# A change to a kernel

A Trainium2 kernel in raw Bass. Each change is traced through the code before it is run; then its result is given, and at the end why.

## The inputs

The reference program's inputs, by name, type and shape:

~~~text
x: float32 [2, 256, 256]
ctx_1024: float32 [2, 4096, 256]
mask_BxS2_bk0: bool [2, 4096]
mask_BxS2_ik0: int32 [2, 4096]
L0_xattn_Wq: float32 [256, 256]
L0_xattn_bq: float32 [256]
L0_xattn_Wk: float32 [256, 256]
L0_xattn_bk: float32 [256]
L0_xattn_Wv: float32 [256, 256]
L0_xattn_bv: float32 [256]
L0_xattn_Wo: float32 [256, 256]
L0_xattn_bo: float32 [256]
L0_attn_scale1: float32 [256]
L0_attn_scale2: float32 [256]
L0_attn_gamma: float32 [256]
L0_attn_qkv_w: float32 [768, 256]
L0_attn_proj_w: float32 [256, 256]
L0_attn_proj_b: float32 [256]
L0_attn_conv1_w: float32 [512, 256]
L0_attn_conv1_b: float32 [512]
L0_attn_conv2_w: float32 [256, 512]
L0_attn_conv2_b: float32 [256]
L0_ffn_w1_w: float32 [1024, 256]
L0_ffn_w1_s: float32 [1024]
L0_ffn_w2_w: float32 [1024, 256]
L0_ffn_w2_s: float32 [1024]
L0_ffn_h1_w: float32 [1024, 1024]
L0_ffn_h1_s: float32 [1024]
L0_ffn_h2_w: float32 [1024, 1024]
L0_ffn_h2_s: float32 [1024]
L0_ffn_w3_w: float32 [256, 1024]
L0_ffn_w3_s: float32 [256]
L1_xattn_Wq: float32 [256, 256]
L1_xattn_bq: float32 [256]
L1_xattn_Wk: float32 [256, 256]
L1_xattn_bk: float32 [256]
L1_xattn_Wv: float32 [256, 256]
L1_xattn_bv: float32 [256]
L1_attn_Wq: float32 [256, 256]
L1_attn_Wk: float32 [256, 256]
L1_attn_Wv: float32 [256, 256]
L1_attn_gamma: float32 [1]
L1_ffn_gate_w: float32 [8, 256]
L1_ffn_w_gate: float32 [8, 128, 256]
L1_ffn_w_up: float32 [8, 128, 256]
L1_ffn_w_down: float32 [8, 256, 128]
L2_xattn_Wq: float32 [256, 256]
L2_xattn_bq: float32 [256]
L2_xattn_Wk: float32 [256, 256]
L2_xattn_bk: float32 [256]
L2_xattn_Wv: float32 [256, 256]
L2_xattn_bv: float32 [256]
L2_attn_W_k: float32 [256, 256]
L2_attn_W_v: float32 [256, 256]
L2_attn_W_o: float32 [256, 256]
L2_ffn_router_w: float32 [256, 8]
L2_ffn_router_b: float32 [8]
L2_ffn_routed_w1: float32 [8, 256, 128]
L2_ffn_routed_w3: float32 [8, 256, 128]
L2_ffn_routed_w2: float32 [8, 128, 256]
L2_ffn_shared_w1: float32 [2, 256, 128]
L2_ffn_shared_w3: float32 [2, 256, 128]
L2_ffn_shared_w2: float32 [2, 128, 256]
L3_xattn_q_w: float32 [256, 256]
L3_xattn_q_b: float32 [256]
L3_xattn_k_w: float32 [256, 256]
L3_xattn_k_b: float32 [256]
L3_xattn_v_w: float32 [256, 256]
L3_xattn_v_b: float32 [256]
L3_attn_Wq: float32 [256, 256]
L3_attn_Wk: float32 [256, 256]
L3_attn_Wv: float32 [512, 256]
L3_attn_Wg: float32 [512, 256]
L3_attn_Wo: float32 [256, 512]
L3_attn_gnorm_w: float32 [128]
L3_ffn_wq: float32 [256, 256]
L3_ffn_bq: float32 [256]
L3_ffn_wk: float32 [256, 256]
L3_ffn_bk: float32 [256]
L3_ffn_wv: float32 [256, 256]
L3_ffn_bv: float32 [256]
L3_ffn_wo: float32 [256, 256]
L3_ffn_bo: float32 [256]
L3_ffn_ln1_g: float32 [256]
L3_ffn_ln1_b: float32 [256]
L3_ffn_ln2_g: float32 [256]
L3_ffn_ln2_b: float32 [256]
L3_ffn_wr: float32 [256, 8]
L3_ffn_w1: float32 [8, 256, 1024]
L3_ffn_b1: float32 [8, 1024]
L3_ffn_w2: float32 [8, 1024, 256]
L3_ffn_b2: float32 [8, 256]
~~~

## The kernel

This version passes the check below. Parts that the changes do not touch are left out, as marked.

~~~python
import itertools
from contextlib import ExitStack
import numpy as np
import concourse.bass as bass
from concourse import mybir
ALU = mybir.AluOpType
ACT = mybir.ActivationFunctionType
F32 = mybir.dt.float32
BF16 = mybir.dt.bfloat16
U8 = mybir.dt.uint8
I32 = mybir.dt.int32
AX = mybir.AxisListType.X
T = 512
# ... lines 14 to 17 left out
PACK = {
    "c": [("ident", 128), ("triu", 128), ("iota8", 32), ("ones", 128)],
    "s0": [("Wq", 512), ("Wk", 512), ("Wv", 512), ("Wo", 512), ("bq", 2), ("bk", 2), ("bv", 2), ("bo", 256)],
    "s1": [("qkv", 1536), ("proj", 512), ("conv1", 1024), ("conv2", 1024), ("s1", 2), ("s2", 2),
           ("gamma", 256), ("pb", 256), ("c1b", 4), ("c2b", 256), ("bd16", 128)],
    "s2": [("w1", 2048), ("w2", 2048), ("w3", 2048), ("w1s", 8), ("w2s", 8), ("h1s", 8), ("h2s", 8), ("w3s", 256)],
    "s2h": [(f"h{i}", 1024) for i in range(16)],
    "s3": [("Wq", 512), ("Wk", 512), ("Wv", 512), ("bq", 2), ("bk", 2), ("bv", 256)],
    "s4": [("Wq", 512), ("Wk", 512), ("Wv", 512), ("gamma", 1)],
    "s5": [("gate", 16), ("esel", 1024)] + [(f"{k}{e}", 256) for e in range(8) for k in ("g", "u", "d")],
    "s6": [("Wq", 512), ("Wk", 512), ("Wv", 512), ("bq", 2), ("bk", 2), ("bv", 256)],
# ... lines 29 to 35 stand in the diff
            ("g1", 2), ("b1n", 2), ("g2", 256), ("b2n", 256), ("wr", 16), ("b1", 64), ("b2", 256), ("dsel", 128),
            ("iota", 128)],
    "s11e": [(f"{k}{e}", 2048) for e in range(8) for k in ("w1_", "w2_")],
}
def places():
    at, where, span = 0, {}, {}
    for stage, entries in PACK.items():
        start = at
        for name, cols in entries:
            where[stage, name] = (at - start, cols)
# ... lines 46 to 48 left out
WHERE, SPAN, TOTAL = places()
class Silent:
    def then_inc(self, *a):
        return self
    def op(self, *a, **k):
        return self
    wait_ge = dma_start = matmul = transpose = activation = copy = mul = op
    tensor_scalar = tensor_tensor = tensor_copy = tensor_reduce = reciprocal = op
    memset = bn_stats = bn_aggr = scalar_tensor_tensor = op
class Program:
    def __init__(self, name, e, semaphore, at):
        self.name, self.e, self.semaphore, self.at = name, e, semaphore, at
        self.count, self.seen, self.latest = {}, {}, None
    def inc(self, what, *point, by=1):
        what = f"{self.name}_{what}"
        self.count[what] = self.count.get(what, 0) + by
        assert self.at.get(point, (what,))[0] == what, point
        self.latest = self.at[point] = (what, self.count[what])
        return self.semaphore(what), by
    def lands(self, what, *point):
        return self.inc(what, *point, by=16)
    def end(self, stage):
        self.at["end", self.name, stage] = self.latest
    def wait_ge(self, *points):
        need = {}
        for p in points:
            if p is None:
                continue
            what, value = self.at.get(p, (None, 0))
            assert what or type(self.e) is Silent, p
            if value > max(self.seen.get(what, 0), need.get(what, 0)):
                need[what] = value
        for what, value in need.items():
            self.seen[what] = value
            self.e.wait_ge(self.semaphore(what), value)
    def wait_last(self):
        what, value = self.latest
# ... lines 86 to 88 left out
class Banks:
    def __init__(self, has):
        self.has, self.busy, self.rings = has, {}, []
    def ring(self, *slots):
        self.rings.append(Ring(self, slots))
        return self.rings[-1]
# ... lines 95 to 98 left out
    def of(self, *use):
        return self.has.get(use, (0, 1))
class Ring:
    def __init__(self, banks, slots):
        self.banks, self.slots, self.i = banks, slots, 0
    def take(self, use, *gone):
        slot = self.slots[self.i % len(self.slots)]
        self.i += 1
        before = [p for b in slot for p in self.banks.busy.get(b, ())]
        for b in slot:
            self.banks.busy[b] = gone
        assert self.banks.has.setdefault(use, slot) == slot, use
        return slot[0], before
def mm(te, o, pairs, first=True, final=True):
    n = len(pairs)
    for k, (l, r) in enumerate(pairs):
        last = te.matmul(o, l, r, start=first and k == 0, stop=final and k == n - 1, skip_group_check=True)
    return last
def mat(a, kt):
    return a.rearrange("p (k o) -> p k o", k=kt)
def tok(i):
    return slice(i * 128, i * 128 + 128)
def up8(a):
    return a.unsqueeze(2).to_broadcast([128, 4, 8])
def perceiver(nc, pack, x_in, ctx_n, ctx_t, mask0, mask1, rows9, out):
    with ExitStack() as ctx:
        def sb(name, shape, dt=F32):
            return ctx.enter_context(nc.sbuf_tensor(name, shape, dt))
        PS = ctx.enter_context(nc.psum_tensor("PS", [128, 8, 512], F32))
        CT = sb("CT", [128, 2, 8192])
        CN = sb("CN", [128, 64, 256])
        X = sb("X", [128, 4, 256])
        H = sb("H", [128, 4, 256])
        HT = sb("HT", [128, 2, 512])
        CST = sb("CST", [128, SPAN["c"][1]])
        SM = sb("SM", [128, 1200])
        AR = sb("AR", [128, 15640])
        CNf = CN[:].rearrange("p a b -> p (a b)")
        CTf = CT[:].rearrange("p a b -> p (a b)")
        Hf = H[:].rearrange("p a b -> p (a b)")
# ... lines 139 to 143 left out
        def view(base, off, *shape):
            n = int(np.prod(shape))
            a = base[:, off:off + n]
            if len(shape) == 2:
                a = a.rearrange("p (a b) -> p a b", b=shape[1])
            if len(shape) == 3:
                a = a.rearrange("p (a b c) -> p a b c", b=shape[1], c=shape[2])
            if len(shape) == 4:
                a = a.rearrange("p (a b c d) -> p a b c d", b=shape[1], c=shape[2], d=shape[3])
            return a
# ... lines 154 to 156 left out
        def sm(*shape):
            n = int(np.prod(shape))
            a = view(SM, sm_at[0], *shape)
            sm_at[0] += n
            assert sm_at[0] < 1150
            return a
        def placed(stage, base, off, first=None, end=None):
# ... lines 164 to 168 left out
            got = {}
# ... lines 170 to 178 left out
        banks = Banks(has)
        PB = banks.ring((0,), (1,), (2,), (3,), (4,), (5,))
        def bank(*use):
            return PS[:, banks.of(*use)[0], :]
# ... lines 183 to 196 left out
        def norm_dve(dv, s, src, dst, mv, rs, *points, name="h"):
            ve = dv.e
            dv.wait_ge(*points)
# ... lines 200 to 206 left out
        def stats_dve(dv, s, src, st, mv, i, name, *points):
            dv.wait_ge(*points)
            dv.e.bn_stats(st[:, i, :], src[:, i, :]).then_inc(*dv.inc("norm", name + "_st", s, i))
            dv.wait_ge((name + "_st", s, i))
            dv.e.bn_aggr(mv[:, i, :], st[:, i, :]).then_inc(*dv.inc("norm", name + "_mv", s, i))
        def norm_act(ac, s, rs, name="h"):
# ... lines 213 to 218 left out
        def rms_act(ac, s, name, src, junk, ss, rs, *points):
            for i in range(4):
                ac.wait_ge(*points[i])
                ac.e.activation(junk[:, i, :], src[:, i, :], ACT.Square, accum_out=ss[:, i:i + 1]).then_inc(
# ... lines 223 to 225 left out
        def rms_dve(dv, s, name, src, dst, ss, rs):
# ... lines 227 to 231 left out
            for i in range(4):
                dv.wait_ge((name + "_rs", s))
                ve.tensor_scalar(dst[:, i, :], src[:, i, :], rs[:, i:i + 1], None, ALU.mult).then_inc(
                    *dv.inc("norm", name, s, i))
        def turn_pe(pe, s, name, src, rows, gone):
            for i in range(4):
                b, before = PB.take((name, s, i), *gone(i))
                pe.wait_ge(*before, (rows, s, i), ("cst",))
                pe.e.transpose(PS[:, b, 0:128], src[:, i, 0:128], ident)
                pe.e.transpose(PS[:, b, 128:256], src[:, i, 128:256], ident).then_inc(
                    *pe.inc("turned", name + "_ps", s, i))
        def turn_out(pr, s, name, dst, which):
            for i in range(which, 4, 2):
                pr.wait_ge((name + "_ps", s, i))
                copy = pr.e.copy if which else pr.e.tensor_copy
                copy(dst[:, :, tok(i)], bank(name, s, i)[:, 0:256].rearrange("p (k t) -> p k t", k=2)).then_inc(
                    *pr.inc("turn", name, s, i))
        def turn_all(pe, s, name, src, rows):
            turn_pe(pe, s, name, src, rows, lambda i: [(name, s, i)])
        def add_row_pool(pl, s, row, *points):
            for i in range(4):
                pl.wait_ge(*points)
                pl.e.tensor_tensor(X[:, i, :], X[:, i, :], row, ALU.add).then_inc(*pl.inc("row", "row", s, i))
        def add_x_dve(dv, s, i, use, *points):
            dv.wait_ge(*points)
            dv.e.tensor_tensor(X[:, i, :], bank(*use)[:, 0:256], X[:, i, :], ALU.add).then_inc(*dv.inc("x", "x", s, i))
# ... lines 258 to 268 stand in the diff
        md9 = nc.dram_tensor("mask_row", (2, KEYS), BF16, kind="Internal").ap()
        KEY_JOBS = [(b, m, c) for b in range(2) for m in range(2) for c in range(8)]
        JOBS = {}
# ... lines 272 to 278 stand in the diff
                upto[kind] += 1
        assert upto == {"k": 32, "v": 32}, upto
        def job_halves(kind, n):
            if kind == "k":
                b2, m, c = KEY_JOBS[n]
                s0 = b2 * KEYS + c * 512
                return [(slice(0, 512), [(Wk9[:, kt, tok(m)], CT[:, kt, s0:s0 + 512])], kt == 0, kt == 1)
# ... lines 286 to 310 stand in the diff
                ac.wait_ge(("job_ps", kind, n), ("stored", kind, n - 2) if n > 1 else ("v_ones",))
                ac.e.copy(v[:, :, :, 0:16], ps.rearrange("p (y h r) -> p y h r", y=2, r=16)).then_inc(
                    *ac.inc("keys", "job", kind, n))
        def jobs_act(ac, jobs):
            for kind, n in jobs:
                job_act(ac, kind, n)
# ... lines 317 to 323 stand in the diff
            pl.wait_last()
            ge.tensor_tensor(r, r, p[:, 0, :], ALU.subtract).then_inc(*pl.inc("split", "rest", 9, n))
            pl.wait_last()
            ge.tensor_copy(p[:, 1, :], r).then_inc(*pl.inc("split", "p1", 9, n))
            pl.wait_last()
            ge.tensor_tensor(p[:, 2, :], r, p[:, 1, :], ALU.subtract).then_inc(*pl.inc("split", "p2", 9, n))
# ... lines 330 to 337 left out
        def jobs_pool(pl, place, *points):
            for kind, n in JOBS[place]:
                if kind == "k":
                    pl.wait_ge(*points)
                job_pool(pl, kind, n)
        def job_sp(sp, kind, n):
            if kind == "k":
                b2, m, c = KEY_JOBS[n]
                sp.wait_ge(("p2", 9, n))
                sp.e.dma_start(kd9[:, b2, m * 128:m * 128 + 128, c * 512:c * 512 + 512].rearrange("s p t -> p s t"),
                               KP9[n % 2]).then_inc(*sp.lands(f"k_out{n % 2}", "stored", kind, n))
            else:
                sp.wait_ge(("job", kind, n))
                sp.e.dma_start(vd9[:, n // 16, n % 16, :], VS9[n % 2]).then_inc(
                    *sp.lands(f"v_out{n % 2}", "stored", kind, n))
        def jobs_sp(sp, *places):
            for place in places:
                for kind, n in JOBS[place]:
                    job_sp(sp, kind, n)
# ... lines 357 to 398 left out
        def xattn(s, W, scale, places, masked):
            sm_begin()
            rs_n, st, mv = sm(4), sm(4, 6), sm(4, 2)
            Wq, Wk, Wv = (mat(W[k], 2) for k in ("Wq", "Wk", "Wv"))
# ... lines 403 to 405 left out
            OT, CX = HT, Hf.rearrange("p (k t) -> p k t", k=2)
# ... lines 407 to 411 left out
            def pe_part(pe):
# ... lines 413 to 451 left out
                src, Wf, ready = OT, Wv, [("ot", s, i) for i in range(4)]
                if project:
# ... lines 454 to 458 left out
                    src, Wf, ready = CX, mat(W["Wo"], 2), [("cx", s, m) for m in range(2)]
# ... lines 460 to 499 left out
                        ve.tensor_reduce(mxc[:, i, c:c + 1], o, AX, ALU.max).then_inc(*dv.inc("score", "mxc", s, i, c))
# ... lines 501 to 683 left out
                ve.tensor_copy(KV1[:, i, 256:512], bank("kv", 1, i)[:, 256:512]).then_inc(*dv.inc("proj", "v", 1, i))
# ... lines 685 to 690 left out
                ve.tensor_copy(c, ps[:, 128:129]).then_inc(*dv.inc("mixed", "ksum", 1, b2, m))
# ... lines 692 to 697 left out
                ve.tensor_scalar(t, ps[:, 256:512], 1e-6, None, ALU.add).then_inc(*dv.inc("mixed", "den", 1, b2, m))
# ... lines 699 to 708 left out
                ve.tensor_tensor(y, y, HB1[:, i, :], ALU.add).then_inc(*dv.inc("proj", "yh", 1, i))
# ... lines 710 to 749 left out
            ge.tensor_tensor(W1["pb"], W1["pb"], W1["gamma"], ALU.mult).then_inc(*pl.inc("row", "pbg", 1))
# ... lines 751 to 753 left out
                ge.tensor_tensor(HB1[:, i, :], H[:, i, :], W1["pb"], ALU.add).then_inc(*pl.inc("row", "hb", 1, i))
# ... lines 755 to 765 left out
        for name, cols in PACK["s2"]:
# ... lines 767 to 979 left out
        def logits_dve(dv, s, lg, row=None):
# ... lines 981 to 1122 left out
        COLS = (0, 1, 2, 0, 1, 0)
# ... lines 1124 to 1139 left out
        def split_done(*key):
            return [("p0", *key), ("p1", *key), ("p2", *key)]
# ... lines 1142 to 1155 left out
        def attention(s, QP, KP, VP, CTX, PT, RC, dsel, scale, ready, AO=None, BD=None, free=None):
            P1, ST = banks.ring((0,), (1,)), banks.ring((2, 3, 4, 5))
            R = len(PT)
# ... lines 1159 to 1188 left out
            def dve_part(dv):
                ve = dv.e
                for what, u in attention_steps():
# ... lines 1192 to 1195 left out
                    if what == "fold":
                        ps, r = bank("fold", s, u), RC[:, u % 2, :]
# ... lines 1198 to 1230 left out
        def values_dve(dv, s, VP, row=None):
# ... lines 1232 to 1235 left out
                    dv.e.tensor_copy(by_head(VP[:, n, :]), p).then_inc(*dv.inc("proj", "v", s, n))
# ... lines 1237 to 1251 left out
        def pe_7(pe):
# ... lines 1253 to 1260 left out
            for g in range(4):
                pe.wait_ge(("sq", 7, g))
                te.matmul(PS[:, banks.of("q", 7, g)[0], :], W7["nsel"], SQ7[:, g, :], start=False, stop=True,
                          skip_group_check=True).then_inc(*pe.inc("proj", "n_ps", 7, g))
# ... lines 1265 to 1296 left out
        def act_7(ac):
# ... lines 1298 to 1303 left out
            for g in range(4):
                ac.wait_ge(("qp", 7, g))
                ac.e.activation(KP7[:, g, :], bank("q", 7, g), ACT.Identity, scale=W7["rows"][:, 2:3],
                                bias=W7["rows"][:, 3:4]).then_inc(*ac.inc("proj", "kp", 7, g))
# ... lines 1308 to 1319 left out
        def sync_7(sp):
            se = sp.e
            after(sp, 7)
            se.dma_start(*w8_load).then_inc(*sp.lands("w8", "w", 8))
# ... lines 1324 to 1338 left out
        def dve_8(dv):
# ... lines 1340 to 1356 left out
            ve.tensor_reduce(den8, R8, AX, ALU.add).then_inc(*dv.inc("route", "den", 8))
# ... lines 1358 to 1363 left out
        def act_8(ac):
# ... lines 1365 to 1368 left out
            ac.e.activation(ex8, ex8, ACT.Exp).then_inc(*ac.inc("route", "ex", 8))
# ... lines 1370 to 1376 left out
        def sync_8(sp):
            after(sp, 8)
            sp.e.dma_start(*w8_late).then_inc(*sp.lands("w8b", "late", 8))
            jobs_sp(sp, "b8")
            for q in range(4):
                sp.wait_ge(*[("stored", "v", n) for n in range(16)])
                sp.e.dma_start(CNf[:, 2304 * q:2304 * q + 2304], vd9[:, 0, 4 * q:4 * q + 4, :]).then_inc(
# ... lines 1384 to 1390 stand in the diff
        o = 12288
        RT9 = [view(AR, o + 512 * k, 512) for k in range(2)]
        CX9 = [view(AR, o + 1024 + 256 * k, 256) for k in range(2)]
# ... lines 1394 to 1456 stand in the diff
                pe.wait_ge(*before, *ht_all(9))
                mm(te, PS[:, b, :], [(Wq9[:, kt, tok(m)], HT[:, kt, :]) for kt in range(2)]).then_inc(
# ... lines 1459 to 1465 stand in the diff
                    turn_rows(n)
# ... lines 1467 to 1499 stand in the diff
            ve = dv.e
            after(dv, 9)
            ve.tensor_copy(IDB9, ident).then_inc(*dv.inc("fill", "idb", 9))
            ve.memset(MM9, 0.0).then_inc(*dv.inc("fill", "mm0", 9))
            dv.wait_ge(("mm0", 9))
# ... lines 1505 to 1516 stand in the diff
                dv.wait_ge(("mm_hi", 9, n))
                ve.tensor_tensor(MM9[:, a, :, 98], mxs9[:, a, :], MM9[:, a, :, 97], ALU.subtract).then_inc(
                    *dv.inc("best", "mm_lo", 9, n))
            def turn_rows(n):
# ... lines 1521 to 1530 stand in the diff
                    best(n, k)
                if what == "best_rows":
                    best_rows(n)
                if what == "turn_rows":
# ... lines 1535 to 1541 stand in the diff
                        x = X[:, 2 * b2 + i, 16 * h:16 * h + 16]
                        dv.wait_ge(("ri", 9, n), ("row", 9, 3))
                        ve.scalar_tensor_tensor(out=x, in0=ps[:, i, 0:16], scalar=ri9[:, n, i:i + 1], in1=x, op0=ALU.mult,
                                                op1=ALU.add).then_inc(*dv.inc("mixed", "fin", 9, n))
                    if h == 15:
                        x_done(dv, 9, 2 * b2, ("fin", 9, n))
                        x_done(dv, 9, 2 * b2 + 1, ("fin", 9, n))
            dv.end(9)
        def act_9(ac):
            ae = ac.e
            begin_act(ac, 9, s9_rs)
            warm(ac, ACT.Exp)
# ... lines 1554 to 1574 stand in the diff
                split_p2_pool(pl, (9, "q", m), QP9[:, 2, m, :], RT9[m], QP9[:, 1, m, :])
            pl.wait_last()
            add_row_pool(pl, 9, W9["bv"], *h_all(9))
            for place in ("b9", "s9", "heads"):
                jobs_pool(pl, place)
            pl.end(9)
        W10, w10_load = placed("s10", CNf, 0)
        def sync_9(sp):
            se = sp.e
            def fetch(n, *points):
                b2, h = HEADS[n]
                k = n % 4
                out = [("stored", "k", 16 * b2 + 8 * (h // 8) + c) for c in range(8)]
                for r, part in enumerate(ROWS):
                    sp.wait_ge(*out, *points)
                    se.dma_start(KSL[k][16 * r:16 * r + 16], kd9[part, b2, 16 * h:16 * h + 16, :]).then_inc(
                        *sp.lands(f"fetch{k}", "fetched", n))
                sp.wait_ge(("mask_out",))
                se.dma_start(KSL[k][96:97], md9[b2:b2 + 1, :]).then_inc(*sp.lands(f"fetch{k}", "fetched", n))
                if n < 4:
# ... lines 1595 to 1623 stand in the diff
        sm_begin()
        s10_rs = sm(4)
        ss10, rr10 = sm(4, 4), sm(4, 4)
        RQ, RK = view(CTf, 0, 2, 512), view(CTf, 1024, 2, 512)
# ... lines 1628 to 1632 left out
        turned10 = [("Wq", "Wqs", RQ, 0.125, 0), ("Wq", "Wqs", RQ, 0.125, 1), ("Wk", "Wks", RK, 1.0, 0),
# ... lines 1634 to 1637 left out
        def pe_10(pe):
# ... lines 1639 to 1657 left out
            for b2, h in bh:
# ... lines 1659 to 1664 left out
                z.then_inc(*pe.inc("score", "at_ps", 10, b2, h))
            for i in range(4):
# ... lines 1667 to 1672 left out
                z.then_inc(*pe.inc("mixed", "o_ps", 10, i))
# ... lines 1674 to 1686 left out
        def dve_10(dv):
# ... lines 1688 to 1691 left out
            for n, (a, s, dst, sc, m) in enumerate(turned10):
# ... lines 1693 to 1699 left out
                ve.tensor_scalar(dst[:, m, :], tA, sc, None, ALU.mult).then_inc(*dv.inc("rotate", "rot", n))
            for b2, h in bh:
                dv.wait_ge(("at_ps", 10, b2, h))
                ve.tensor_tensor(AT10[:, 4 * b2 + h, :].rearrange("p (j t) -> p j t", j=2),
                                 bank("at", 10, b2, h).rearrange("p (j t) -> p j t", j=2), dec10[:, :, h, :],
                                 ALU.mult).then_inc(*dv.inc("score", "at", 10, b2, h))
            for i in range(4):
                dv.wait_ge(("o_ps", 10, i))
                ve.tensor_copy(OO[:, i, :], bank("o", 10, i)).then_inc(*dv.inc("mixed", "oo", i))
# ... lines 1709 to 1731 left out
        def act_10(ac):
            ae = ac.e
# ... lines 1734 to 1910 left out
                ve.tensor_tensor(QP11[:, g, cols], QP11[:, g, cols], bank("best", 11, u)[:, 0:256], ALU.add).then_inc(
                    *dv.inc("best", "mq", 11, u))
# ... lines 1913 to 2012 left out
        def act_11(ac):
            ae = ac.e
# ... lines 2015 to 2029 left out
            for what, e in expert_steps():
# ... lines 2031 to 2035 left out
                if what == "hidden":
                    for m in range(4):
                        ac.wait_ge(("hh_ps", e, 1), ("yy_ps", e - 2) if e > 1 else None)
                        ae.activation(HH11[p][:, 4 + m, :], bank("hh", e, 1)[:, tok(m)], ACT.Relu,
                                      bias=W11["b1"][:, e * 8 + 4 + m:e * 8 + 5 + m]).then_inc(
# ... lines 2041 to 2045 left out
        def pool_11(pl):
            ge = pl.e
# ... lines 2048 to 2055 left out
        def sync_11(sp):
            se = sp.e
# ... lines 2058 to 2117 left out
        def sync_program(sp):
# ... lines 2119 to 2131 left out
            sp.e.dma_start(out.rearrange("b (i p) d -> p (b i) d", p=128), X[:]).then_inc(*sp.lands("out", "out"))
# ... lines 2133 to 2140 left out
        def _(eng):
            sync_program(Program("sp", eng, semaphore, at))
        @block.tensor
        def _(eng):
            tensor_program(Program("pe", eng, semaphore, at))
        @block.vector
        def _(eng):
            vector_program(Program("dve", eng, semaphore, at))
        @block.scalar
        def _(eng):
            scalar_program(Program("act", eng, semaphore, at))
        @block.gpsimd
        def _(eng):
# ... lines 2154 to 2173 left out
def _constants():
# ... lines 2175 to 2179 left out
    c["ones"] = np.ones((128, 128), np.float32)
    c["bd16"] = np.kron(np.eye(8), np.ones((16, 16))).astype(np.float32)
    c["bd32"] = np.kron(np.eye(4), np.ones((32, 32))).astype(np.float32)
    ds = np.zeros((128, 128), np.float32)
    for j in range(4):
        ds[32 * j + 16, 32 * j:32 * j + 32] = 1.0
    c["dsel"] = ds
    p = np.arange(128)
    p = p % 32
    c["nsel"] = np.where((p[:, None] < 16) & ((p[None, :] == 16) | (p[None, :] == 17))
# ... lines 2190 to 2195 stand in the diff
    c["esel"] = esel.reshape(128, 1024)
    inv = (1.0 / np.float32(10000.0) ** (np.arange(0, 64, 2, dtype=np.float32) / np.float32(64))).astype(np.float32)
    ang = (np.arange(256, dtype=np.float32)[None, :] * inv[:, None]).astype(np.float32)
    cos, sin = np.cos(ang).astype(np.float32), np.sin(ang).astype(np.float32)
    c["cos"] = np.concatenate([cos, cos, cos, cos])
    c["sin"] = np.concatenate([-sin, sin, -sin, sin])
    gam = (1.0 - np.exp2(-5.0 - np.arange(4, dtype=np.float32))).astype(np.float32)
# ... lines 2203 to 2206 left out
def _pack(a):
    R = _rows_to_partitions
# ... lines 2209 to 2213 left out
    L = "L0_xattn_"
    put("s0", Wq=R(a[L + "Wq"]), Wk=R(a[L + "Wk"].T), Wv=R(a[L + "Wv"]), Wo=R(a[L + "Wo"]), bq=_col(a[L + "bq"]),
        bk=_col(a[L + "bk"]), bv=_col(a[L + "bv"]), bo=_row(a[L + "bo"]))
    L = "L0_attn_"
    put("s1", qkv=R(a[L + "qkv_w"].T), proj=R(a[L + "proj_w"].T), conv1=R(a[L + "conv1_w"].T),
        conv2=R(a[L + "conv2_w"].T), s1=_col(a[L + "scale1"]), s2=_col(a[L + "scale2"]), gamma=_row(a[L + "gamma"]),
        pb=_row(a[L + "proj_b"]), c1b=_col(a[L + "conv1_b"]), c2b=_row(a[L + "conv2_b"]))
    L = "L0_ffn_"
# ... lines 2222 to 2227 left out
    for st, L in (("s3", "L1_xattn_"), ("s6", "L2_xattn_")):
        put(st, Wq=R(a[L + "Wq"].T), Wk=R(a[L + "Wk"]), Wv=R(a[L + "Wv"].T), bq=_col(a[L + "bq"]),
            bk=_col(a[L + "bk"]), bv=_row(a[L + "bv"]))
    L = "L1_attn_"
    put("s4", Wq=R(a[L + "Wq"].T), Wk=R(a[L + "Wk"].T), Wv=R(a[L + "Wv"].T),
        gamma=np.broadcast_to(a[L + "gamma"].reshape(1, 1), (128, 1)))
    L = "L1_ffn_"
# ... lines 2235 to 2237 left out
    L = "L2_attn_"
    put("s7", Wkp=R(_pad_out(a[L + "W_k"].T)), Wk=R(a[L + "W_k"].T), Wvp=R(_pad_out(a[L + "W_v"].T)),
        Wo=_pad_in(a[L + "W_o"].T))
    L = "L2_ffn_"
# ... lines 2242 to 2245 left out
    L = "L3_xattn_"
    put("s9", Wq=R(a[L + "q_w"].T), Wk=R(a[L + "k_w"].T), Wv=R(a[L + "v_w"].T), bq=_col(a[L + "q_b"]),
        bk=_col(a[L + "k_b"]), bv=_row(a[L + "v_b"]))
    L = "L3_attn_"
    def swap(w):
        return np.ascontiguousarray(w.reshape(4, 2, 32, 256)[:, ::-1]).reshape(256, 256)
    put("s10", Wq=R(a[L + "Wq"].T), Wqs=R(swap(a[L + "Wq"]).T), Wk=R(a[L + "Wk"].T), Wks=R(swap(a[L + "Wk"]).T),
        Wv=R(a[L + "Wv"].T), Wg=R(a[L + "Wg"].T), Wo=R(a[L + "Wo"].T), gn=_row(a[L + "gnorm_w"]))
    L = "L3_ffn_"
    bk = _pad_out(a[L + "bk"].reshape(1, 256)).reshape(16, 32)
    bk[:, 16] = 1.0
    b2 = np.zeros((128, 256), np.float32)
    b2[:8] = a[L + "b2"]
    put("s11", Wq=R(_pad_out(a[L + "wq"])), Wk=R(_pad_out(a[L + "wk"])), Wv=R(a[L + "wv"]), Wo=_pad_in(a[L + "wo"]),
        bq=_col(_pad_out(a[L + "bq"].reshape(1, 256))), bk=_col(bk), bv=_row(a[L + "bv"]), bo=_row(a[L + "bo"]),
# ... lines 2261 to 2265 left out
    for stage, entries in PACK.items():
        for name, cols in entries:
            o, _ = WHERE[stage, name]
# ... lines 2269 to 2298 left out
~~~

## The check

Each version is built for the chip and then run in the instruction-level simulator with its race detector on. The run must end, and the outputs must be finite and agree with the reference within bounds. A version can fail by a data race, a semaphore race, a deadlock, NaN or inf, wrong values, a read of memory that it has not written, or a refusal by the build. The simulator fills memory that was never written with NaN and refuses most reads of bytes that still belong to an earlier tile. The race detector takes semaphore waits and drains, with what follows from them, as order. Queue order serves between TensorE's matmuls and transposes, except in the row-tile case below; on another engine it does not order a compute instruction's write after an earlier compute instruction's read, whatever the distance. It also counts as data races, when nothing orders them, two engines on one PSUM bank and 32-partition quadrant, reads included; two matmuls from different row tiles of one tiling mode into one bank and quadrant; and two Pool instructions in which different Q7 cores both read or both write the same 16 partitions, the cores being counted from each operand's start partition. A wait on an engine's compute instruction covers its earlier compute instructions. Most reads of SBUF or PSUM bytes last written under another tensor's name are refused, padding included.

## Change 1, to the kernel above

~~~diff
--- before.py
+++ after.py
@@ -29,7 +29,8 @@
     "s7": [("Wkp", 1024), ("Wk", 512), ("Wvp", 1024), ("Wo", 1024), ("bd32", 128), ("nsel", 128),
            ("dsel", 128), ("rows", 4)],
     "s8": [("rw", 16), ("rb", 32), ("esel", 1024)] + [(f"{k}{e}", 256) for e in range(10) for k in ("g", "u", "d")],
-    "s9": [("Wq", 512), ("Wk", 512), ("Wv", 512), ("bq", 2), ("bk", 2), ("bv", 256), ("sum17", 17)],
+    "s9": [("Wq", 512), ("Wk", 512), ("Wv", 512), ("bq", 2), ("bk", 2), ("bv", 256), ("sum17", 17),
+           ("select", 288)],
     "s10": [("Wq", 512), ("Wqs", 512), ("Wk", 512), ("Wks", 512), ("Wv", 1024), ("Wg", 1024), ("Wo", 1024),
             ("gn", 128), ("cos", 256), ("sin", 256), ("decay", 2048)],
     "s11": [("Wq", 1024), ("Wk", 1024), ("Wv", 512), ("Wo", 1024), ("bq", 4), ("bk", 4), ("bv", 256), ("bo", 256),
@@ -258,11 +259,11 @@
             x_done(dv, s, i, ("x", s, i))
         W9, w9_load = placed("s9", CNf, 9216)
         o = 9216 + SPAN["s9"][1]
-        KR9 = [view(CNf, o + 512 * k, 512) for k in range(5)]
-        KP9 = [view(CNf, o + 2560 + 768 * k, 768).bitcast(BF16).rearrange("p (s t) -> p s t", s=3) for k in range(2)]
-        VS9f = CNf[:, o + 4096:o + 5248]
+        KR9 = [view(CNf, o + 512 * k, 512) for k in range(4)]
+        KP9 = [view(CNf, o + 2048 + 768 * k, 768).bitcast(BF16).rearrange("p (s t) -> p s t", s=3) for k in range(2)]
+        VS9f = CNf[:, o + 3584:o + 4736]
         VS9 = [VS9f[:, 576 * k:576 * k + 576] for k in range(2)]
-        MI9, MB9 = view(CNf, o + 5248, 64).bitcast(I32), view(CNf, o + 5312, 32).bitcast(BF16)
+        MI9, MB9 = view(CNf, o + 4736, 64).bitcast(I32), view(CNf, o + 4800, 32).bitcast(BF16)
         Wq9, Wk9, Wv9 = mat(W9["Wq"], 2), mat(W9["Wk"], 2), mat(W9["Wv"], 2)
         kd9 = nc.dram_tensor("k_parts", (3, 2, 256, KEYS), BF16, kind="Internal").ap()
         vd9 = nc.dram_tensor("v_ones", (128, 2, 16, 576), F32, kind="Internal").ap()
@@ -272,7 +273,7 @@
         upto = {"k": 0, "v": 0}
         for place, kinds in (("b1", "kvkv"), ("s1a", "v"), ("s1b", "vv"), ("s1c", "v"), ("b2", "kv"), ("b3", "kv"),
                              ("b4", "kv"), ("b5", "kvk"), ("b6", "kvkv"), ("b7", "kvk"), ("s7", "v"), ("b8", "kvkv"),
-                             ("b9", "kkk"), ("s9", "vvvvvkkkvkvkv"), ("heads", "vvvvvvvvkkkkkkkkkkk")):
+                             ("b9", "vv"), ("s9", "kkkvvv"), ("heads", "kv" * 8 + "vvv" + "k" * 8)):
             JOBS[place] = []
             for kind in kinds:
                 JOBS[place].append((kind, upto[kind]))
@@ -286,25 +287,26 @@
                         for kt in range(2)]
             return [(slice(y * 256, y * 256 + 256), [(CT[:, kt, (2 * n + y) * 128:(2 * n + y) * 128 + 128], Wv9[:, kt, :])
                                                      for kt in range(2)], True, True) for y in range(2)]
-        def job_half_pe(pe, kind, n, half, b, *points):
+        def job_half_pe(pe, ring, kind, n, half):
             cols, pairs, first, final = job_halves(kind, n)[half]
-            pe.wait_ge(*points, ("w", 9))
-            z = mm(pe.e, PS[:, b, cols], pairs, first, final)
+            if half == 0:
+                b, before = ring.take(("job", kind, n), ("job", kind, n))
+                pe.wait_ge(*before, ("w", 9))
+            z = mm(pe.e, bank("job", kind, n)[:, cols], pairs, first, final)
             if half:
                 z.then_inc(*pe.inc("keys", "job_ps", kind, n))
         def job_pe(pe, ring, kind, n):
-            b, before = ring.take(("job", kind, n), ("job", kind, n))
-            job_half_pe(pe, kind, n, 0, b, *before)
-            job_half_pe(pe, kind, n, 1, b)
+            for half in range(2):
+                job_half_pe(pe, ring, kind, n, half)
         def jobs_pe(pe, place):
             for kind, n in JOBS[place]:
                 job_pe(pe, PB, kind, n)
-        def job_act(ac, kind, n, ps=None):
-            ps = bank("job", kind, n) if ps is None else ps
+        def job_act(ac, kind, n):
+            ps = bank("job", kind, n)
             if kind == "k":
                 m = KEY_JOBS[n][1]
-                ac.wait_ge(("job_ps", kind, n), ("p2", 9, n - 5) if n > 4 else None)
-                ac.e.activation(KR9[n % 5], ps, ACT.Identity, bias=W9["bk"][:, m:m + 1]).then_inc(
+                ac.wait_ge(("job_ps", kind, n), ("p2", 9, n - 4) if n > 3 else None)
+                ac.e.activation(KR9[n % 4], ps, ACT.Identity, bias=W9["bk"][:, m:m + 1]).then_inc(
                     *ac.inc("keys", "job", kind, n))
             else:
                 v = VS9[n % 2].rearrange("p (y c) -> p y c", y=2)[:, :, 0:272].rearrange("p y (h r) -> p y h r", r=17)
@@ -317,7 +319,7 @@
         def job_pool(pl, kind, n):
             if kind == "v":
                 return
-            ge, r, p = pl.e, KR9[n % 5], KP9[n % 2]
+            ge, r, p = pl.e, KR9[n % 4], KP9[n % 2]
             pl.wait_ge(("job", kind, n), ("stored", kind, n - 2) if n > 1 else None)
             pl.wait_last()
             ge.tensor_copy(p[:, 0, :], r).then_inc(*pl.inc("split", "p0", 9, n))
@@ -1384,7 +1386,7 @@
                     *sp.lands(f"v_in{q}", "v_in", 0, q))
         sm_begin()
         s9_rs = sm(4)
-        MX9, mxs9, ri9 = sm(2, 2, 8), sm(2, 2), sm(32, 2)
+        MX9, mxs9, ri9 = sm(2, 2, 4), sm(2, 2), sm(32, 2)
         QS9 = view(AR, 0, 4096).bitcast(BF16).rearrange("p (h t) -> p h t", h=16)
         KSL = [view(AR, 4096 + 2048 * k, 2048).bitcast(BF16) for k in range(4)]
         QP9 = view(AR, 10240, 1536).bitcast(BF16).rearrange("p (s m t) -> p s m t", s=3, m=2)
@@ -1394,63 +1396,88 @@
         o += 1536
         MM9 = view(AR, o, 256).bitcast(BF16).rearrange("p (a i r) -> p a i r", a=2, i=2)
         IDB9 = view(AR, o + 256, 64).bitcast(BF16)
-        PT9 = [view(a, 0, 4, 256) for a in (Hf, HT[:].rearrange("p a b -> p (a b)"), AR[:, o + 320:o + 1344])]
+        PT9 = [view(a, 0, 4, 256) for a in (Hf, HT[:].rearrange("p a b -> p (a b)"), AR[:, 12288:13312],
+                                            AR[:, o + 320:o + 1344])]
+        SEL9 = W9["select"].bitcast(BF16).rearrange("p (o s r) -> p o s r", o=2, s=3)
         VP9b = [CTf[:, 8192 * (n // 14) + 288 * (n % 14):8192 * (n // 14) + 288 * (n % 14) + 288] for n in range(28)]
         VP9b += [VS9f[:, 288 * n:288 * n + 288] for n in range(4)]
-        qd9 = nc.dram_tensor("q_parts", (3, 256, 512), BF16, kind="Internal").ap()
         HEADS = [(b, h) for b in range(2) for h in range(16)]
-        V_LAST = max(n for n, (kind, j) in enumerate(JOBS["heads"]) if kind == "v")
+        jobs, HEAD_JOBS = list(JOBS["heads"]), []
+        for n in range(21):
+            HEAD_JOBS.append({step: jobs.pop(0) for step in ((2, 6) if n < 6 else (2,))})
+        assert not jobs
+        V_LAST = max(n for n, given in enumerate(HEAD_JOBS) for job in given.values() if job[0] == "v")
         def start_steps():
             jobs = list(JOBS["s9"])
-            for _ in range(6):
+            for _ in range(2):
                 yield ("job", *jobs.pop(0))
-            for u in range(24):
-                yield "best", u // 16, u % 16
-                if u % 3 == 2 and jobs:
+            for u in range(12):
+                if u in (0, 1, 3, 5):
+                    yield "select", (u + 1) // 2, 0
+                if u > 5 and jobs:
                     yield ("job", *jobs.pop(0))
-                if u == 15:
+                yield "best", u // 8, u % 8
+                if u == 7:
                     yield "best_rows", 0, 0
-                if u == 18:
+                if u == 9:
                     yield "turn_rows", 0, 0
             assert not jobs
         def head_steps():
             for n in range(32):
                 for s in range(8):
-                    i, u = 8 * n + s, 16 * n + 2 * s + 24
+                    i = 8 * n + s
                     yield "score", n, s
-                    if u < 512:
-                        yield "best", u // 16, u % 16
+                    job = HEAD_JOBS[n].get(s) if n < len(HEAD_JOBS) else None
+                    if job:
+                        yield ("half", *job)
+                    if i + 12 < 256:
+                        yield "best", (i + 12) // 8, (i + 12) % 8
+                    if job:
+                        yield ("job", *job)
                     if s == 4 and n + 1 < 32:
                         yield "best_rows", n + 1, 0
                     if s == 3 and n:
                         yield "finish", n - 1, 0
                     if s == 5 and n + 1 < 32:
                         yield "turn_rows", n + 1, 0
-                    if s > 5 and n < len(JOBS["heads"]):
-                        yield "job", n, s - 6
-                    if i > 1:
+                    if i % 2 and i > 2:
+                        yield "mix", (i - 3) // 8, (i - 3) % 8
                         yield "mix", (i - 2) // 8, (i - 2) % 8
-                    if u < 512:
-                        yield "best", u // 16, u % 16 + 1
             yield "mix", 31, 6
             yield "mix", 31, 7
             yield "finish", 31, 0
-        P9, PR9, ST9 = banks.ring((0,), (1,)), banks.ring((2,), (3,), (4,), (5,)), banks.ring((2, 3), (4, 5))
+        BP9, SR9 = banks.ring((0, 1), (2, 3)), banks.ring((4,), (5,), (6,))
+        PB4 = banks.ring((2,), (3,), (4,), (5,))
+        def selected(g):
+            return [8 * (g // 2) + 2 * k + g % 2 for k in range(4)]
         def pe_9(pe):
             te = pe.e
             begin_pe(pe, 9)
             def best(n, u):
                 b2, h = HEADS[n]
-                b, before = P9.take(("best", 9, n, u), ("best", 9, n, u))
-                pe.wait_ge(*before, ("fetched", n), ("q_in",))
-                te.matmul(PS[:, b, :], QS9[0:97, h, tok(2 * b2 + u // 8)],
-                          KSL[n % 4][0:97, (u % 8) * 512:(u % 8) * 512 + 512], start=True, stop=True,
-                          skip_group_check=True).then_inc(*pe.inc("best", "best_ps", 9, n, u))
+                b, before = BP9.take(("best", 9, n, u), ("best", 9, n, u))
+                pe.wait_ge(*before, ("fetched", n), ("ones_row",), ("qs", h))
+                for y in range(2):
+                    c = 2 * (u % 4) + y
+                    z = te.matmul(PS[:, b + y, :], QS9[0:97, h, tok(2 * b2 + u // 4)],
+                                  KSL[n % 4][0:97, c * 512:c * 512 + 512], start=True, stop=True, skip_group_check=True)
+                z.then_inc(*pe.inc("best", "best_ps", 9, n, u))
             def turn_rows(n):
-                pb = PS[:, 6 + n % 2, 256:384].bitcast(BF16)
-                pe.wait_ge(("mm_lo", 9, n), ("idb", 9), ("fin", 9, n - 2) if n > 1 else None)
+                b, before = SR9.take(("rows", n), ("mrow", 9, n))
+                pb = PS[:, b, 0:128].bitcast(BF16)
+                pe.wait_ge(*before, ("mm_lo", 9, n), ("idb", 9))
                 te.transpose(pb[:, 0:128], MM9[:, n % 2, 0, :], IDB9)
                 te.transpose(pb[:, 128:256], MM9[:, n % 2, 1, :], IDB9).then_inc(*pe.inc("turned", "row_ps", 9, n))
+            def select(g):
+                m, odd = g // 2, g % 2
+                got = [PB4.take(("sel", h), ("qs", h)) for h in selected(g)]
+                pe.wait_ge(*[p for _, before in got for p in before], *split_done(9, "q", m))
+                for s in range(3):
+                    for k, (b, _) in enumerate(got):
+                        r = slice(32 * k, 32 * k + 32)
+                        z = te.matmul(PS[0:96, b, :], SEL9[r, odd, s, :], QP9[r, s, m, :], start=s == 0, stop=s == 2,
+                                      skip_group_check=True)
+                z.then_inc(*pe.inc("proj", "sel_ps", g))
             turn_all(pe, 9, "ht", H, "h")
             for m in range(2):
                 b, before = PB.take(("q", 9, m), ("r", 9, "q", m))
@@ -1459,7 +1486,9 @@
                     *pe.inc("proj", "q_ps", 9, m))
             for what, n, k in start_steps():
                 if what == "job":
-                    job_pe(pe, PR9, n, k)
+                    job_pe(pe, SR9, n, k)
+                if what == "select":
+                    select(n)
                 if what == "best":
                     best(n, k)
                 if what == "turn_rows":
@@ -1467,33 +1496,36 @@
             for what, n, k in head_steps():
                 if what == "score":
                     b2, h = HEADS[n]
-                    b, before = ST9.take(("st", 9, n, k), ("e", 9, n, k))
-                    pe.wait_ge(*before, ("mrow", 9, n))
-                    for y in range(4):
-                        z = te.matmul(PS[:, b + y // 2, (y % 2) * 256:(y % 2) * 256 + 256],
-                                      KSL[n % 4][0:99, (4 * k + y) * 128:(4 * k + y) * 128 + 128],
-                                      QS9[0:99, h, b2 * 256:b2 * 256 + 256], start=True, stop=True, skip_group_check=True)
-                    z.then_inc(*pe.inc("score", "st_ps", 9, n, k))
+                    for y in range(2):
+                        b, before = SR9.take(("st", 9, n, k, y), ("e", 9, n, k, y))
+                        pe.wait_ge(*before, ("mrow", 9, n))
+                        for z in range(2):
+                            c = 4 * k + 2 * y + z
+                            last = te.matmul(PS[:, b, z * 256:z * 256 + 256], KSL[n % 4][0:99, c * 128:c * 128 + 128],
+                                             QS9[0:99, h, b2 * 256:b2 * 256 + 256], start=True, stop=True,
+                                             skip_group_check=True)
+                        last.then_inc(*pe.inc("score", "st_ps", 9, n, k, y))
                 if what == "best":
                     best(n, k)
-                if what == "job":
-                    job_half_pe(pe, *JOBS["heads"][n], k, 7 - n % 2, ("mrow", 9, n + 1))
+                if what in ("half", "job"):
+                    job_half_pe(pe, SR9, n, k, what == "job")
                 if what == "turn_rows":
                     turn_rows(n)
                 if what == "finish":
-                    pe.wait_ge(("cx", 9, n))
+                    b, before = SR9.take(("fin", n), ("fin", 9, n))
+                    pe.wait_ge(*before, ("cx", 9, n))
                     for i in range(2):
-                        z = te.matmul(PS[:, 6 + n % 2, 384 + 17 * i:401 + 17 * i], CX9[n % 2][:, tok(i)], W9["sum17"],
-                                      start=True, stop=True, skip_group_check=True)
+                        z = te.matmul(PS[:, b, 17 * i:17 * i + 17], CX9[n % 2][:, tok(i)], W9["sum17"], start=True,
+                                      stop=True, skip_group_check=True)
                     z.then_inc(*pe.inc("mixed", "fin_ps", 9, n))
                 if what == "mix":
                     b2, h = HEADS[n]
-                    taken = ("job", *JOBS["heads"][n - 1]) if 0 < n <= len(JOBS["heads"]) else ("mrow", 9, n)
-                    pe.wait_ge(("e", 9, n, k), taken, ("v_in", 0, k // 2) if b2 == 0 else ("v_in", 1))
+                    pe.wait_ge(("e", 9, n, k, 0), ("e", 9, n, k, 1), ("cx", 9, n - 1) if n else None,
+                               ("v_in", 0, k // 2) if b2 == 0 else ("v_in", 1))
                     for y in range(4):
                         v = VP9b[4 * k + y] if b2 else VP9[:, 4 * k + y, :]
-                        z = te.matmul(PS[32 * y:32 * y + 32, 6 + n % 2, 0:256], v[:, 17 * h:17 * h + 32],
-                                      PT9[(8 * n + k) % 3][:, y, :], start=k == 0, stop=k == 7, skip_group_check=True)
+                        z = te.matmul(PS[32 * y:32 * y + 32, 7, 0:256], v[:, 17 * h:17 * h + 32],
+                                      PT9[(8 * n + k) % 4][:, y, :], start=k == 0, stop=k == 7, skip_group_check=True)
                     z.then_inc(*pe.inc("mixed", "mix", 9, n, k))
             pe.end(9)
         def dve_9(dv):
@@ -1505,12 +1537,13 @@
             ve.memset(MM9[:, :, :, 96], 1.0).then_inc(*dv.inc("fill", "mm", 9))
             norm_dve(dv, 9, X, H, xmv, s9_rs, *x_norm(9))
             def best(n, u):
+                b = banks.of("best", 9, n, u)[0]
                 dv.wait_ge(("best_ps", 9, n, u), ("mxs", 9, n - 2) if n > 1 else None)
-                ve.tensor_reduce(MX9[:, n % 2, u // 8, u % 8:u % 8 + 1], bank("best", 9, n, u), AX, ALU.max).then_inc(
-                    *dv.inc("best", "best", 9, n, u))
+                ve.tensor_reduce(MX9[:, n % 2, u // 4, u % 4:u % 4 + 1], PS[:, b:b + 2, :].rearrange("p a b -> p (a b)"), AX,
+                                 ALU.max).then_inc(*dv.inc("best", "best", 9, n, u))
             def best_rows(n):
                 a = n % 2
-                dv.wait_ge(("best", 9, n, 15))
+                dv.wait_ge(("best", 9, n, 7))
                 ve.tensor_reduce(mxs9[:, a, :], MX9[:, a], AX, ALU.max).then_inc(*dv.inc("best", "mxs", 9, n))
                 dv.wait_ge(("mxs", 9, n), ("mm", 9), ("row_ps", 9, n - 2) if n > 1 else None)
                 ve.tensor_copy(MM9[:, a, :, 97], mxs9[:, a, :]).then_inc(*dv.inc("best", "mm_hi", 9, n))
@@ -1521,10 +1554,11 @@
                 b2, h = HEADS[n]
                 dv.wait_ge(("row_ps", 9, n))
                 ve.tensor_copy(QS9[96:99, h, b2 * 256:b2 * 256 + 256],
-                               PS[:, 6 + n % 2, 256:384].bitcast(BF16)[96:99, :]).then_inc(*dv.inc("turn", "mrow", 9, n))
+                               bank("rows", n)[:, 0:128].bitcast(BF16)[96:99, :]).then_inc(*dv.inc("turn", "mrow", 9, n))
             turn_out(dv, 9, "ht", HT, 0)
             for m in range(2):
                 split_r_dve(dv, (9, "q", m), bank("q", 9, m), RT9[m], W9["bq"][:, m:m + 1], 0.25, ("q_ps", 9, m))
+            for m in range(2):
                 split_d_dve(dv, (9, "q", m), QP9[:, 0, m, :], RT9[m])
             for what, n, k in itertools.chain(start_steps(), head_steps()):
                 if what == "best":
@@ -1535,7 +1569,7 @@
                     turn_rows(n)
                 if what == "finish":
                     b2, h = HEADS[n]
-                    ps = PS[:, 6 + n % 2, 384:418].rearrange("p (i r) -> p i r", i=2)
+                    ps = bank("fin", n)[:, 0:34].rearrange("p (i r) -> p i r", i=2)
                     dv.wait_ge(("fin_ps", 9, n))
                     ve.reciprocal(ri9[:, n, :], ps[:, :, 16]).then_inc(*dv.inc("mixed", "ri", 9, n))
                     for i in range(2):
@@ -1554,21 +1588,28 @@
             turn_out(ac, 9, "ht", HT, 1)
             for m in range(2):
                 split_p0_act(ac, (9, "q", m), QP9[:, 0, m, :], RT9[m])
+            for m in range(2):
                 split_p1_act(ac, (9, "q", m), QP9[:, 1, m, :], RT9[m])
             for what, n, k in start_steps():
                 if what == "job":
                     job_act(ac, n, k)
+                if what == "select":
+                    for h in selected(n):
+                        ac.wait_ge(("sel_ps", n))
+                        ae.copy(QS9[0:96, h, :], bank("sel", h)[0:96, :]).then_inc(*ac.inc("proj", "qs", h))
             for what, n, k in head_steps():
                 if what == "score":
-                    b, i = banks.of("st", 9, n, k)[0], 8 * n + k
-                    ac.wait_ge(("st_ps", 9, n, k), ("mix", 9, (i - 3) // 8, (i - 3) % 8) if i > 2 else None)
-                    ae.activation(PT9[i % 3], PS[:, b:b + 2, :].rearrange("p a (c q) -> p (a c) q", c=2),
-                                  ACT.Exp).then_inc(*ac.inc("exp", "e", 9, n, k))
-                if what == "job" and k == 1:
-                    job_act(ac, *JOBS["heads"][n], PS[:, 7 - n % 2, :])
+                    i = 8 * n + k
+                    for y in range(2):
+                        ac.wait_ge(("st_ps", 9, n, k, y), ("mix", 9, (i - 4) // 8, (i - 4) % 8) if i > 3 else None)
+                        ae.activation(PT9[i % 4][:, 2 * y:2 * y + 2, :],
+                                      bank("st", 9, n, k, y).rearrange("p (c q) -> p c q", c=2), ACT.Exp).then_inc(
+                            *ac.inc("exp", "e", 9, n, k, y))
+                if what == "job":
+                    job_act(ac, n, k)
                 if what == "mix" and k == 7:
                     ac.wait_ge(("mix", 9, n, 7), ("fin_ps", 9, n - 2) if n > 1 else None)
-                    ae.copy(CX9[n % 2], PS[:, 6 + n % 2, 0:256]).then_inc(*ac.inc("mixed", "cx", 9, n))
+                    ae.copy(CX9[n % 2], PS[:, 7, 0:256]).then_inc(*ac.inc("mixed", "cx", 9, n))
             end_act(ac, 9)
         def pool_9(pl):
             for m in range(2):
@@ -1595,29 +1636,25 @@
                     se.dma_start(KSL[k][97:99].bitcast(F32), rows9[1:3, 0:2048]).then_inc(
                         *sp.lands(f"fetch{k}", "fetched", n))
             after(sp, 9)
-            se.dma_start(view(AR, 0, 4096)[96:97], rows9[0:1, :]).then_inc(*sp.lands("q_in", "q_in"))
+            se.dma_start(view(AR, 0, 4096)[96:97], rows9[0:1, :]).then_inc(*sp.lands("ones_row", "ones_row"))
             fetch(0)
+            jobs_sp(sp, "b9")
             fetch(1)
-            sp.wait_ge(*split_done(9, "q", 0), *split_done(9, "q", 1))
-            for s in range(3):
-                se.dma_start(qd9[s].rearrange("(m p) t -> p m t", p=128), QP9[:, s]).then_inc(*sp.lands("q_out", "q_out"))
-            for r, s in enumerate(COLS):
-                sp.wait_ge(("q_out",))
-                se.dma_start(QS9[16 * r:16 * r + 16], qd9[s].rearrange("(h d) t -> d h t", d=16)).then_inc(
-                    *sp.lands("q_in", "q_in"))
+            jobs_sp(sp, "s9")
             fetch(2)
-            jobs_sp(sp, "b9", "s9")
             for what, n, k in head_steps():
-                if what == "score" and k == 0 and n + 3 < 32:
-                    fetch(n + 3, ("st_ps", 9, n - 1, 7) if n else None)
-                if what == "job" and k == 1:
-                    job_sp(sp, *JOBS["heads"][n])
-                    if n == V_LAST:
+                if what == "score" and k == 0:
+                    if n + 3 < 32:
+                        fetch(n + 3, ("st_ps", 9, n - 1, 7, 1) if n else ("sel_ps", 3))
+                    if 0 < n <= len(HEAD_JOBS):
+                        for kind, j in HEAD_JOBS[n - 1].values():
+                            job_sp(sp, kind, j)
+                    if n == V_LAST + 1:
                         sp.wait_ge(*[("stored", "v", j) for j in range(16, 32)])
                         for t, count in ((0, 14), (14, 14), (28, 4)):
                             dst = (CTf[:, 0:4032], CTf[:, 8192:12224], VS9f)[t // 14]
-                            se.dma_start(dst, vd9.rearrange("p b j c -> p b (j c)")[:, 1, 288 * t:288 * t + 288 * count]).then_inc(
-                                *sp.lands("v_in1", "v_in", 1))
+                            src = vd9.rearrange("p b j c -> p b (j c)")[:, 1, 288 * t:288 * t + 288 * count]
+                            se.dma_start(dst, src).then_inc(*sp.lands("v_in1", "v_in", 1))
                 if what == "mix" and (n, k) == (15, 7):
                     sp.wait_ge(("mix", 9, 15, 7))
                     se.dma_start(*w10_load).then_inc(*sp.lands("w10", "w", 10))
@@ -2190,6 +2227,12 @@
                          & (np.arange(128)[:, None] // 32 == np.arange(128)[None, :] // 32), -0.5, 0.0).astype(np.float32)
     c["rows"] = np.stack([p != 17, p == 17, p != 16, p == 16], axis=1).astype(np.float32)
     c["sum17"] = (p[:, None] == np.arange(17)[None, :]).astype(np.float32)
+    sel = np.zeros((4, 2, 16, 2, 3, 6, 16), np.uint16)
+    for r, part in enumerate((0, 1, 2, 0, 1, 0)):
+        for odd in range(2):
+            for d in range(16):
+                sel[:, odd, d, odd, part, r, d] = 0x3F80
+    c["select"] = np.ascontiguousarray(sel.reshape(128, 576)).view(np.float32)
     esel = np.zeros((128, 8, 128), np.float32)
     for e in range(8):
         esel[e, e, :] = 1.0
~~~

### Trace

1. The diff, in order.
   - PACK "s9" gains "select" (288 columns).
   - KR9 goes from five slots to four, so KP9, VS9f, MI9 and MB9 move.
   - JOBS for "b9", "s9" and "heads" are redistributed.
   - job_half_pe takes its own bank from a ring; job_act uses KR9[n % 4] and waits on p2 of n-4; job_pool follows.
   - MX9 shrinks to (2, 2, 4).
   - PT9 has four slots, one of them AR[12288:13312]. SEL9 is added and qd9 is dropped.
   - HEAD_JOBS and the rings BP9, SR9 and PB4 are new; start_steps and head_steps are rewritten.
   - pe_9: best fills two banks, select() replaces the DRAM trip of q, scores go one bank at a time, and mix lives in bank 7.
   - dve_9: one reduce covers two banks, and row and finish banks come from the ring.
   - act_9: qs copies and half exps.
   - sync_9: q_out and q_in go away, "ones_row" appears, and head jobs are stored one head later.
   - _constants: c["select"].

2. Space in CNf. The s9 columns are 3·512 + 2 + 2 + 256 + 17 + 288 = 2101, barring padding in the left-out lines of places(). Then o = 11317, KP9 starts at o+2048 and ends at o+3584, VS9f ends at o+4736, and MB9 ends at o+4832 = 16149. CN has 16384 columns, so everything fits, and VP9 keeps columns 0 to 9215.

3. Job counts. After "b8" there are 13 k and 16 v. "b9" gives v 18; "s9" `kkkvvv` gives k 16 and v 21. "heads" is `"kv" * 8 + "vvv" + "k" * 8`, 27 jobs, ending at k 32 and v 32, so `assert upto` holds. HEAD_JOBS takes two per head for n = 0..5 (jobs 0..11) and one for n = 6..20 (jobs 12..26); `assert not jobs` holds.

4. Is the selection matrix right? The array (4, 2, 16, 2, 3, 6, 16) reshapes to 128 rows of 576 uint16, which is 288 floats. Row 32k + 16·odd + d carries 0x3F80, bf16 1.0, at (odd, part, r, d). Head 8m + 2k + odd owns exactly those rows of QP9's chunk m, and `selected` returns 8(g//2) + 2k + g%2. Values agree.

5. Do the K=32 row tiles of select collide in PSUM? PB4.take is called four times per select, so row tile k always lands in bank 2+k. Four row tiles use four banks, and the three accumulating passes stay within one row tile each. The next select waits for the qs copies through `before`. Operands are bf16 in SBUF with 32-aligned starts. No clash.

6. QS9 writers. Rows 0:96 come from ACT under "qs", row 96 from the "ones_row" DMA, and rows 96:99 from DVE at "mrow". best waits `("fetched", n), ("ones_row",), ("qs", h)`. The DVE rewrite of row 96 follows row_ps, mm_lo and all eight bests of that head; only that head's b2 half is touched. Ordered.

7. PT9[2] lies on RT9 (12288 to 13311). Its first exp needs a score, which needs mrow, then best, then qs, then sel_ps, and select waits on `*split_done(9, "q", m)` for both m. RT9's last reads precede it.

8. Pipeline arithmetic. mix i-3 and i-2 are issued at odd i > 2: i=3 gives 0 and 1, i=5 gives 2 and 3, i=255 gives 252 and 253, and the tail gives 254 and 255. exp i waits on mix i-4; exp 4 needs mix 0, issued at i=3, and exp 6 needs mix 2, issued at i=5. best of head n+1, k=7 is issued at i = 8n+3, before best_rows at s=4. mix(n-1, 7) is issued at i = 8n+1, before finish at s=3. Bank 7 is guarded by `("cx", 9, n - 1)`. These close.

9. Is the SP queue able to make progress at the start? fetch(0) needs k 0..7, stored by "b5". fetch(1) precedes the "s9" stores, and start_steps' bests reach only heads 0 and 1. fetch(2) comes after. No cycle there.

10. Head-phase SP order, the moved store. At score k == 0 of head n, the code first runs `fetch(n + 3, ...)` and only afterwards `for kind, j in HEAD_JOBS[n - 1].values(): job_sp(sp, kind, j)`. Every fetch waits on `out = [("stored", "k", 16 * b2 + 8 * (h // 8) + c) for c in range(8)]`, increments that SP's own stores make.
   - n=5: fetch(8), HEADS (0, 8), needs k 8..15, all stored in "s9".
   - n=13: fetch(16), (1, 0), needs k 16..23. k 23 is job 14, in HEAD_JOBS[8], stored at n=9. Fine.
   - n=21: fetch(24), (1, 8), needs k 24..31. These are jobs 19..26; job 26, k 31, is in HEAD_JOBS[20] because 12 + (20-6) = 26.

11. Is k 31 already stored by the time of fetch(24)? HEAD_JOBS[20] is handed to job_sp at n = 21, since `0 < n <= len(HEAD_JOBS)` reads 21 <= 21 and indexes n-1 = 20. That loop stands after the fetch in the same trip. At n = 20 only HEAD_JOBS[19], k 30, is stored. So SP blocks at `sp.wait_ge(*out, *points)`.

12. Could a different increment meet the wait? Stores go to `f"k_out{n % 2}"`; k 31 is the sixteenth odd job, so its point is k_out1 = 256. The fifteen earlier ones reach 240, and no other printed line uses k_out1. Both this wait and the missing increment belong to SP, so no other engine can release it. `seen` does not skip it, since 256 has never been waited for by SP. PE then stalls at best for head 24.

13. Could the build refuse first on `assert what or type(self.e) is Silent`? The Silent engine and the shared `at` table indicate an earlier recording pass; other waits, such as SP's on PE's points, rely on that too. The point would thus be known and the wait emitted.

14. Remaining places. KR9's four slots match `("p2", 9, n - 4) if n > 3`, and p2 is the last reader of r. The v_in load at V_LAST + 1 comes after that head's stores, so it does not share the flaw. The two-bank reduce matches BP9's slots, and MX9's four columns match u % 4.

15. Weighing: no earlier race or bad value appeared in the printed lines. The self-wait at n = 21 is met on every schedule: SP waits for k 31's store, which it would issue only after that wait. The forecast is a hang.

Verdict before the run: it deadlocks (chance of passing: 3 in 100).

### Result

The version deadlocked.

~~~text
DeadlockException: Deadlock detected!
simulate(): machine quiescent with 33 timeline(s) still parked — deadlock:
  core 0 I-12598: parked on SemWait { wait: SyncWait { sync_type: semaphore, id: 102, ant_name: Some("pe_score"), wait_mode: sem_ge_imm, wait_value: Some(463), wait_reg: None }, receive_overhead_ns: 4 }
  core 0 I-13585: parked on SemWait { wait: SyncWait { sync_type: semaphore, id: 101, ant_name: Some("pe_proj"), wait_mode: sem_ge_imm, wait_value: Some(139), wait_reg: None }, receive_overhead_ns: 8 }
  core 0 I-525: parked on SemWait { wait: SyncWait { sync_type: semaphore, id: 165, ant_name: Some("sp_k_out1"), wait_mode: sem_ge_imm, wait_value: Some(256), wait_reg: None }, receive_overhead_ns: 0 }
  core 0 I-5927: parked on SemWait { wait: SyncWait { sync_type: semaphore, id: 190, ant_name: Some("sp_fetch0"), wait_mode: sem_ge_imm, wait_value: Some(800), wait_reg: None }, receive_overhead_ns: 29 }
[cut]
~~~

## Trying a fix

Steps 10 to 12 found it. I-525's wait for sp_k_out1 at 256 is the store of k 31, queued behind fetch(24). I-5927's sp_fetch0 at 800 is head 24's fetched point: 128 + 6·112. The repair puts HEAD_JOBS[n - 1]'s stores before the fetch.

~~~diff
--- before.py
+++ after.py
@@ -1645,9 +1645,9 @@
             for what, n, k in head_steps():
                 if what == "score" and k == 0:
-                    if n + 3 < 32:
-                        fetch(n + 3, ("st_ps", 9, n - 1, 7, 1) if n else ("sel_ps", 3))
                     if 0 < n <= len(HEAD_JOBS):
                         for kind, j in HEAD_JOBS[n - 1].values():
                             job_sp(sp, kind, j)
+                    if n + 3 < 32:
+                        fetch(n + 3, ("st_ps", 9, n - 1, 7, 1) if n else ("sel_ps", 3))
                     if n == V_LAST + 1:
                         sp.wait_ge(*[("stored", "v", j) for j in range(16, 32)])
~~~

At n = 21 the store of k 31 now precedes fetch(24). The new order adds waits for jobs of head n-1 before fetch(n+3). PE reaches those jobs with bests of head n+1 at most, fetched at trip n-2, so no new cycle arises. DMA counts and space stay unchanged. The remaining risk is a race or a wrong value in what the hang hid, such as heads 24 to 31 or stage 10. Chance of passing: 87 in 100.

The patched version passed the check.

The run confirms that with the stores first SP gets past trip 21 and nothing later fails the check; the patched version was not run on a chip. The patch cures the fault. It gives up an overlap: at trips 1 to 21, fetch(n + 3) is now issued only after the waits for head n - 1's jobs. Another repair, not run, would be to give the loop of `sync_9` a branch `if what == "job":` that calls `job_sp(sp, n, k)`, so that each job is stored within its own head.

## Why change 1 failed

A program cannot pass a wait if the count needs an increment that it issues only later in its own order and that no other increment can replace. The rule comes from the code: SP runs one list. Before the change, `if what == "job" and k == 1:` stored each job in its own head, and the 19 jobs ended at head 18. A chip would hang as well (not run). The Trainium skill's "Debugging Trainium Hangs" lists unsatisfiable semaphore waits among the usual causes.

The trace in hindsight. Step 11 decided it, with step 12's arithmetic.

Step 9 is false where it says fetch(0) "needs k 0..7, stored by "b5"". After "b5" seven k jobs exist, k 0..6; k 7 is the first k of "b6", so the first fetch needs the "b6" store. Its finding that the start does not block still holds, as the patched version ran to the end.

Step 13 rested on a guess about an earlier recording pass. The first result settles that doubt: the build went through and the wait was emitted. Step 10 is wrong, without effect, where it says that k 8..15 are all stored in "s9": only k 13..15 are jobs of "s9", and k 8..12 belong to "b6", "b7" and "b8". Its other figures hold on recount.

To carry over. When stores are moved to a later trip of a queue's loop, work out for each prefetch on that same queue which trip issues the last store it waits for, including the order inside the shared trip.
